# A change to a kernel

A Trainium2 kernel in raw Bass for eight cores. Each change is traced through the code before it is run; then its result is given, and at the end why.

## The inputs

From the reference program:

~~~python
kernel_name = 'mk_seq_postln_d2_jaxref_r8_f47f8d'
~~~

The reference program's inputs, by name, type and shape, before any split over the cores:

~~~text
L0_attn_x: float32 [4, 512, 256]
L0_attn_q_a_w: float32 [256, 192]
L0_attn_q_a_ln_w: float32 [192]
L0_attn_q_b_w: float32 [192, 3072]
L0_attn_kv_a_w: float32 [256, 128]
L0_attn_kv_a_ln_w: float32 [64]
L0_attn_kv_b_w: float32 [64, 4096]
L0_attn_o_w: float32 [2048, 256]
L0_ffn_gate_w: int32 [1024, 256]
L0_ffn_gate_scale: float32 [1024]
L0_ffn_up_w: int32 [1024, 256]
L0_ffn_up_scale: float32 [1024]
L0_ffn_down_w: int32 [256, 1024]
L0_ffn_down_scale: float32 [256]
L1_attn_w_qkv: float32 [256, 768]
L1_attn_w_out: float32 [256, 256]
L1_ffn_up_kernel: float32 [256, 1024]
L1_ffn_up_bias: float32 [1024]
L1_ffn_down_kernel: float32 [1024, 256]
L1_ffn_down_bias: float32 [256]
~~~

## The kernel

This version passes the check below. Parts that the changes do not touch are left out, as marked.

~~~python
from contextlib import ExitStack
import numpy as np
import concourse.bass as bass
from concourse import mybir
F32 = mybir.dt.float32
BF16 = mybir.dt.bfloat16
F32R = mybir.dt.float32r
U32 = mybir.dt.uint32
ALU = mybir.AluOpType
ACT = mybir.ActivationFunctionType
AX = mybir.AxisListType
P = 128
NCORES = 8
B, T, D = 4, 512, 256
SHARE = NCORES // B
TT = T // P
KD = D // P
H = 16
NP = H // 2
LN_EPS, RMS_EPS = 1e-5, 1e-6
NOPE, ROPE, VH, LAT, QL = 128, 64, 128, 64, 192
# ... lines 22 to 26 left out
QOFF = (0, P, 0, 0)
PT_ROW = (TT - 1) * P
# ... lines 29 to 32 left out
GH = H // GROUPS
I = 1024
KI = I // P
ZERO = 128.0
HD = D // H
OWN = P // SHARE
TO = T // SHARE
TOT = TO // P
HALF = T // 2
ROWS = 32
HG = P // ROWS
# ... lines 44 to 54 stand in the diff
NB = 2048 // BS
ROUND = 1.5 * 2.0 ** 22
FP4_MAX = 6.0
BUFS = 4
LAG0, LAG1 = 3, 4
NEG = -3.0e38
ROOT_GUESS, ROOT_STEPS = 1.835257e-20, 3
CAST_PARTS = 8
CLEAR_PARTS = 4
CAST_FROM = 4
WARM, BUSY = 10, (9, 2, 5)
C_IDENT, C_CAUSAL, C_OWNROW, C_OWNCOL, C_BF = 0, P, 2 * P, 4 * P, 4 * P + OWN
C_SEL, C_SELPAD, C_DEN, C_SIGN, C_HALF = C_BF, C_BF + OWN, C_BF + OWN + 2 * P, C_BF + OWN + 3 * P, C_BF + OWN + 3 * P + 1
C_ALL = C_HALF + 1
V_GATE, V_UP, V_BIAS, V_LNQ, V_ALL = 0, KI, 2 * KI, 3 * KI, 3 * KI + 2
# ... lines 70 to 72 left out
        self.engine, self.sem, self.n = engine, sem, 0
# ... lines 74 to 86 left out
class Prep:
    def __init__(self, sem):
# ... lines 89 to 94 left out
        self.cleared = sem("cleared")
# ... lines 96 to 125 left out
class Mla(Norm):
    def __init__(self, sem, stage):
# ... lines 128 to 146 left out
        self.scored = sem(stage + "_scored")
        self.maxed = sem(stage + "_maxed")
        self.exped = sem(stage + "_exped")
        self.probs_T = sem(stage + "_probs_T")
        self.pT_copied = [sem(stage + f"_pT{i}_copied") for i in range(3)]
        self.pv_done = sem(stage + "_pv_done")
# ... lines 153 to 168 left out
class Mha(Norm):
    def __init__(self, sem, stage):
# ... lines 171 to 178 left out
        self.q_out = sem(stage + "_q_out")
        self.k_out = sem(stage + "_k_out")
        self.v_out = sem(stage + "_v_out")
        self.q_first = sem(stage + "_q_first")
        self.q_ready = sem(stage + "_q_ready")
        self.q_apart_d = sem(stage + "_q_apart_d")
        self.q_apart_a = sem(stage + "_q_apart_a")
        self.k_first = sem(stage + "_k_first")
        self.k_ready = sem(stage + "_k_ready")
# ... lines 188 to 196 stand in the diff
        self.inverted = sem(stage + "_inverted")
        self.sums_spread = sem(stage + "_sums_spread")
        self.ctx_ready = sem(stage + "_ctx_ready")
def build(nc, w, out):
    ctx = ExitStack()
    with ctx:
        def sb(name, shape, dt=F32):
            return ctx.enter_context(nc.sbuf_tensor(name, shape, dt))
        def sem(name):
            return ctx.enter_context(nc.semaphore(name))
        consts = sb("consts", [P, C_ALL])
        consts_bf = sb("consts_bf", [P, C_BF], BF16)
        zeros_bf = sb("zeros_bf", [P, 2 * P], BF16)
# ... lines 210 to 226 left out
        ident, ident_bf = consts[:, C_IDENT:C_IDENT + P], consts_bf[:, C_IDENT:C_IDENT + P]
        causal_bf = consts_bf[:, C_CAUSAL:C_CAUSAL + P]
        ownrow_bf = consts_bf[:, C_OWNROW:C_OWNROW + 2 * P]
        owncol_bf = consts_bf[:, C_OWNCOL:C_OWNCOL + OWN]
        sel = consts[:, C_SEL:C_SEL + OWN]
# ... lines 232 to 240 left out
        arena_r = sb("arena_r", [P, 14336], F32R)
        def view(memory, at, dims):
            v = memory[:, at:at + int(np.prod(dims))]
            names = "abcd"[:len(dims)]
            if len(dims) == 1:
                return v
            return v.rearrange(f"p ({' '.join(names)}) -> p {' '.join(names)}", **dict(zip(names, dims)))
        class At:
            def __init__(self, memory, at=0):
                self.memory, self.at = memory, at
            def take(self, dims):
                v = view(self.memory, self.at, dims)
                self.at += int(np.prod(dims))
                assert self.at <= self.memory.shape[1], (self.at, dims)
                return v
        a, r = At(arena), At(arena_r)
        w_hi, w_lo = r.take([NP, 2, 2, P]), r.take([NP, 2, P])
        qn_hi, qn_lo = r.take([2, T]), r.take([2, T])
        codes_at = r.at
        codes = [r.take([KD * I]) for _ in range(3)]
        wg, wu = (codes[m].rearrange("p (k i) -> p k i", k=KD) for m in range(2))
        wd = codes[2].rearrange("p (i d) -> p i d", i=KI)
        pT_at = At(arena)
        pT = [pT_at.take([(TT + 1) * PT_ROW]) for _ in range(2)]
        a.at = pT_at.at
# ... lines 266 to 271 stand in the diff
        qkv = a.take([TT, QA])
        kaug = a.take([TT, 3 * LAT])
        kT = a.take([2, T])
        sq, qT = view(arena, a.at, [TT, QL + LAT]), a.take([2, T])
        krot, rot = view(arena, a.at, [2, TT, ROPE]), a.take([2, T])
# ... lines 277 to 282 stand in the diff
        owT = view(arena, pT_at.at, [H, D])
        f, r = At(arena), At(arena_r)
        x_parts = [r.take([KD, T]) for _ in range(2)]
        h_parts = r.take([BUFS, 2, HALF])
        w4_up, w4_down = view(arena_r, 0, [KD, I]), view(arena_r, KD * I, [KI, D])
        q_at = r.at
        gate = f.take([BUFS, HALF])
        h_whole = f.take([BUFS, HALF])
        o = At(arena, fp4_at)
        offsets = [o.take([NB, BS]) for _ in range(2)]
        r = At(arena_r, codes_at)
        xoT = f.take([KD, TO])
        x_own = f.take([TOT, D])
# ... lines 296 to 307 stand in the diff
        h_parts1 = r.take([BUFS, 2, TO])
        ctx1 = f.take([NG, TO])
        ctx1n = f.take([NG, TO])
        inverse, inverse_rows = f.take([2, TOT * HG]), f.take([2, TOT * HG, ROWS])
        newton4 = f.take([4, TT])
        assert f.at <= fp4_at
        def w4_natural(m):
            return (w4_up, w4_down)[m].rearrange("p a b -> p (a b)")
        def probs_of(hh, q):
            return probs[hh][:, sum(PROBS[:q]):sum(PROBS[:q + 1])]
        bank = [ctx.enter_context(nc.psum_tensor(f"bank{i}", [P, 512], F32)) for i in range(8)]
        qa_bank, lat_bank = (bank[2], bank[5], bank[6], bank[0]), (bank[5], bank[6], bank[0], bank[2])
# ... lines 320 to 336 stand in the diff
        block = ctx.enter_context(nc.Block())
        @block.sync
        def _(sp):
            sp.dma_start(xT[:], w["xT"]).then_inc(g.xT_loaded, 16)
            sp.dma_start(wqa, w["wqa"]).then_inc(g.qa_loaded, 16)
            sp.dma_start(wkvT[:, 0], w["wkvT"][:, 0]).then_inc(g.wk_loaded, 16)
            for i in range(GROUPS):
                sp.dma_start(wqT[:, GH * i:GH * i + GH, :], w["wqT"][:, GH * i:GH * i + GH, :]).then_inc(g.wq_loaded[i], 16)
                if i == 1:
                    sp.dma_start(prows[:], w["prows"].broadcast_to([P, R_ALL])).then_inc(g.tables_loaded, 16)
# ... lines 347 to 359 left out
            for m, name in enumerate(("fp4_up", "fp4_down")):
                sp.dma_start(fp4[m][:], w[name]).then_inc(g.fp4_loaded[m], 16)
            for to, name in ((wq1, "wq1"), (wk1, "wk1"), (wv1, "wv1"), (wo1, "wo1")):
                sp.dma_start(to[:], w[name]).then_inc(g.l1w_loaded, 16)
            for t in range(TOT):
                sp.wait_ge(f2.ln_done, t + 1)
                sp.dma_start(out[:, t, :], x_tok[:, t, :]).then_inc(stored, 16)
            sp.wait_ge(stored, 16 * TOT)
        @block.gpsimd
        def _(pool):
            pool.memset(eps[:, 0:1], LN_EPS).then_inc(g.cleared, 1)
            pool.memset(eps[:, 1:2], RMS_EPS).then_inc(g.cleared, 1)
            pool.memset(zeros_bf[:], 0.0).then_inc(g.cleared, 1)
# ... lines 373 to 375 left out
            for m, name in enumerate(("gate_codes", "up_codes", "down_codes")):
                pool.dma_start(codes[m], w[name]).then_inc(g.ints_loaded[m], 16)
            def codes_cast(part):
                m, part = divmod(part, CAST_PARTS)
                if part == 0:
                    pool.wait_ge(g.ints_loaded[m], 16)
                of = slice(part * KD * I // CAST_PARTS, (part + 1) * KD * I // CAST_PARTS)
                pool.tensor_scalar(codes[m][:, of], codes[m][:, of].bitcast(F32), -ZERO, None, ALU.add).then_inc(g.ints_cast, 1)
            for n in range(NP):
                for hh in range(2):
                    for q in range(TT):
                        pool.wait_ge(m1.inverted, 3 * (2 * n + hh) + (1, 1, 2, 3)[q])
                        probs_q = probs_of(hh, q)
                        pool.tensor_tensor(probs_q, probs_q, weight[:, hh, q:q + 1].broadcast_to([P, PROBS[q]]), ALU.mult)\
# ... lines 390 to 394 left out
            def newton(z, half, tiles, nth):
# ... lines 396 to 400 left out
                for step in range(ROOT_STEPS):
# ... lines 402 to 406 left out
                    root.did(pool.tensor_scalar(t, t, 1.5, None, ALU.add))
# ... lines 408 to 412 left out
            def fp4_round(m, step):
                blocks = fp4[m][:].rearrange("p (n k) -> p n k", k=BS)
                op, by = ((ALU.add, offsets[m]), (ALU.subtract, offsets[m]),
                          (ALU.mult, unit4[:, m, :].unsqueeze(2).broadcast_to([P, NB, BS])))[step]
# ... lines 417 to 427 left out
            pool.memset(vaug.rearrange("p a b c -> p (a b c)"), 0.0).then_inc(g.cleared, 1)
            pool.wait_ge(g.cleared, 4)
            pool.memset(vaug[:, :, :, HD:HD + 1], 1.0).then_inc(g.cleared, 1)
            newton(f1, 0, TT, 2)
            fp4_round(1, 2)
            def fp4_scale(m):
                pool.wait_ge(g.fp4_clipped, m + 1)
                blocks = fp4[m][:].rearrange("p (n k) -> p n k", k=BS)
                pool.tensor_tensor(blocks, blocks, back4[:, m, :].unsqueeze(2).broadcast_to([P, NB, BS]), ALU.mult)\
# ... lines 437 to 444 stand in the diff
                pool.tensor_copy(w4_natural(m), offsets[m].rearrange("p n k -> p (n k)")).then_inc(g.fp4_ready, 1)
        @block.tensor
        def _(pe):
            def transposed(z, source, half, ready):
                for t in (2 * half, 2 * half + 1):
                    pe.wait_ge(ready, t + 1)
                    for k in range(KD):
                        at = k * HALF + t % 2 * P
                        last = pe.transpose(bank[half][:, at:at + P], source[:, t, k * P:(k + 1) * P], ident)
                last.then_inc(z.xs_T, 1)
            def keep_busy(products):
                for _ in range(products):
                    pe.matmul(bank[2][:, 0:4 * P], ident_bf, consts_bf[:, 0:4 * P], start=True, stop=True)
            z = m1
            pe.wait_ge(g.warm, 1)
            for _ in range(WARM):
                pe.matmul(bank[7][:, :], warm_bf[:, 0:P], warm_bf, start=True, stop=True)
# ... lines 462 to 468 left out
            def latents_T(order):
                for c in order:
                    for t in range(TT):
                        src = (qkv[:, t, 0:P], qkv[:, t, P:2 * P], kaug[:, t, 0:P], kaug[:, t, LAT:3 * LAT])[c]
                        last = pe.transpose(lat_bank[c][:, t * P:(t + 1) * P], src, ident)
                    last.then_inc(z.lat_T, 1)
            pe.wait_ge(g.wk_loaded, 16)
            for i in range(GROUPS):
# ... lines 477 to 481 left out
                for h in range(GH):
                    for rows, k, of in ((slice(0, P), 0, slice(0, P)), (slice(0, QREST), 1, slice(P, QL)),
                                        (slice(QREST, P), 1, slice(P, QL))):
                        at = (k * GH + h) * LAT
                        last = pe.matmul(qfold_bank[i][rows, at:at + LAT], wqT[:, GH * i + h, of],
                                         wkvT[:, 0, GH * i + h, :], start=True, stop=True)
                last.then_inc(g.folded, 1)
            def fold_queries(to, n, r):
                pe.matmul(to[:, :], w_hi[:, n, 0, r, :], qn_hi[:, 0, :], start=True, stop=False)
                pe.matmul(to[:, :], w_hi[:, n, 0, r, :], qn_lo[:, 0, :], start=False, stop=False)
                pe.matmul(to[:, :], w_lo[:, n, r, :], qn_hi[:, 0, :], start=False, stop=False)
                pe.matmul(to[:, :], w_hi[:, n, 1, r, :], qn_hi[:, 1, :], start=False, stop=False)
                return pe.matmul(to[:, :], w_hi[0:QREST, n, 1, r, :], qn_lo[0:QREST, 1, :], start=False, stop=True)
# ... lines 495 to 501 left out
            def scores(n, hh, i, first):
                if not first:
                    pe.wait_ge(z.exped, 8 * n + 4 * hh - 4 + (2, 3, 4)[i])
# ... lines 505 to 507 left out
                for q in STEPS[i]:
                    to, wide, o = scores_bank[i], (q + 1) * P, QOFF[q]
                    pe.matmul(to[:, o:o + wide], qT[:, hh, q * P:(q + 1) * P], kT[:, hh, 0:wide], start=True, stop=False)
                    last = pe.matmul(to[:, o + q * P:o + wide], ident_bf, causal_bf, start=False, stop=True)
                last.then_inc(z.scored, 1)
            def transpose_probs(n, hh, i):
# ... lines 514 to 517 left out
                to = pT_bank[(3 * hh + i) % 2]
                for q in STEPS[i]:
                    for j in range(q + 1):
                        o = QOFF[q] + j * P
                        last = pe.transpose(to[:, o:o + P], probs_of(hh, q)[:, j * P:(j + 1) * P], ident)
                last.then_inc(z.probs_T, 1)
            def contexts(n):
# ... lines 525 to 532 left out
                last.then_inc(z.pv_done, 1)
# ... lines 534 to 544 left out
            def project(half, t, pairs):
                for c in pairs:
                    first, end = c == t % 2 == 0, c == NP - 1 and t % 2 == 1
                    last = pe.matmul(out_banks[half][:, (t % 2) * D:(t % 2 + 1) * D], ctxT[:, c, t * P:(t + 1) * P], wvo[:, c, :],
                                     start=first, stop=end)
                return last
            def head(n, hh, first=False, fold=False):
                last = (n, 0) if hh else (n - 1, 1)
                scores(n, hh, 0, first)
                if hh and n:
                    contexts(n - 1)
                for i in range(3):
                    if first:
# ... lines 558 to 568 left out
                    if first and i == 0:
                        pe.wait_ge(g.fold_lo, 6)
                    if i < 2:
                        scores(n, hh, i + 1, first)
# ... lines 573 to 580 left out
            head(0, 0, first=True, fold=True)
# ... lines 582 to 593 left out
            pe.wait_ge(z.exped, 8 * NP)
# ... lines 595 to 603 left out
            def ffn(z, halves, inputs, hidden, ups, downs, lag):
                steps = halves * KI
                for u in range(steps + lag):
# ... lines 607 to 609 left out
                    if u < steps:
                        if i == 0:
                            pe.wait_ge(z.xT_hi, half + 1 if halves == 2 else TOT)
                            pe.wait_ge(z.xT_lo, half + 1 if halves == 2 else TOT)
                        if u >= BUFS:
                            pe.wait_ge(z.h_whole, u - BUFS + 1)
                        for m, weights in enumerate(ups):
                            to = bank[2 + u % BUFS][:, m * HALF:(m + 1) * HALF]
                            for k in range(KD):
                                for part in range(2):
                                    last = pe.matmul(to, weights[:, k, i * P:(i + 1) * P],
                                                     inputs[part][:, k, half * HALF:(half + 1) * HALF],
                                                     start=(m == k == part == 0), stop=(m == len(ups) - 1 and k == KD - 1 and part == 1))
# ... lines 623 to 629 left out
                    for t in range(2):
                        for part in range(2):
                            to, first, end = (bank[6 + half], 0, 1) if halves == 2 else (bank[6 + t], t, t)
                            last = pe.matmul(to[:, t * D:(t + 1) * D],
                                             hidden[:, (u - lag) % BUFS, part, t * P:(t + 1) * P], downs[:, i, :],
                                             start=(i == part == 0 and t == first), stop=(i == KI - 1 and part == 1 and t == end))
# ... lines 636 to 642 left out
            def keys_out(half):
                for i in range(NG):
                    to = k_bank[half][i // 2][:, (i % 2) * HALF:(i % 2 + 1) * HALF]
                    for k in range(KD):
                        last = pe.matmul(to, wk1[:, k, i * P:(i + 1) * P], xT[:, k, half * HALF:(half + 1) * HALF],
# ... lines 648 to 661 left out
            for k in range(KD):
                for t in range(TT):
                    last = pe.matmul(bank[2][:, k * TO + t * OWN:k * TO + (t + 1) * OWN], x_tok[:, t, k * P:(k + 1) * P], sel,
                                     start=True, stop=True)
            last.then_inc(z.own_T, 1)
            for t in range(TOT):
                for c in range(2):
                    last = pe.matmul(bank[3][:, t * D:(t + 1) * D], selpad[:, c, :], x_tok[:, 2 * t + c, :],
# ... lines 670 to 672 left out
            for i in range(NG):
                if i % 2 == 0:
                    pe.wait_ge(z.k_ready, i // 2 + 1)
                to = q_bank[i // 2][:, (i % 2) * TO:(i % 2 + 1) * TO]
                for k in range(KD):
                    last = pe.matmul(to, wq1[:, k, i * P:(i + 1) * P], xoT[:, k, :], start=(k == 0), stop=(k == KD - 1))
                if i % 2:
                    last.then_inc(z.q_out, 1)
            pe.wait_ge(z.xT_ready, 2)
            pe.wait_ge(f1.scaled, 2)
# ... lines 683 to 724 stand in the diff
                    pe.wait_ge(z.ctx_ready, i - 1)
                for j in range(TT):
# ... lines 727 to 733 stand in the diff
                for t in range(TOT):
                    last = pe.matmul(sums1_of(i)[:, t * HG:(t + 1) * HG], ctx1[:, i, t * P:(t + 1) * P], den_rows[:, ::ROWS],
                                     start=True, stop=True)
                last.then_inc(z.sums_out, 1)
            def spread(i):
                pe.wait_ge(z.inverted, 2 * i + 2)
                for t in range(TOT):
                    last = pe.matmul(ctx1_of(i)[:, t * P:(t + 1) * P],
                                     inverse_rows[:, i % 2, t * HG:(t + 1) * HG, :].rearrange("p a b -> p (a b)"), ident,
                                     start=True, stop=True)
                last.then_inc(z.sums_spread, 1)
            pe.wait_ge(z.q_apart_d, 2)
            pe.wait_ge(z.q_apart_a, 2)
# ... lines 747 to 755 stand in the diff
                    sums_out(h // HG - 1)
                if h % HG == 3 and h > HG:
                    spread(h // HG - 1)
            weighted(NG - 1)
            def projected(groups):
                pe.wait_ge(z.ctx_ready, groups[-1] + 1)
                for t in range(TOT):
                    for i in groups:
                        last = pe.matmul(bank[t][:, 0:D], ctx1n[:, i, t * P:(t + 1) * P], wo1[:, i, :],
# ... lines 765 to 771 stand in the diff
            projected((NG - 1,))
            keep_busy(BUSY[0])
            pe.wait_ge(m2.res_done, TOT)
            for t in range(TOT):
                pe.wait_ge(m2.ln_done, t + 1)
                for k in range(KD):
                    last = pe.transpose(bank[t][:, k * P:(k + 1) * P], x_own[:, t, k * P:(k + 1) * P], ident)
                last.then_inc(f2.xs_T, 1)
                keep_busy(BUSY[t + 1])
# ... lines 781 to 783 left out
        def _(act):
            act.dma_start(params[:], w["params"]).then_inc(g.params_loaded, 16)
            copy = lambda to, src, scale=1.0: act.activation(to, src, ACT.Copy, scale=scale)
            act.preload_act_table_set("natural_log_exp_and_others")
            def inverse_deviation(z, half, tiles, nth):
                of = slice(half * tiles // 2, (half + 1) * tiles // 2)
                act.wait_ge(z.var_ready, of.stop)
                act.activation(lnv[:, of], mv[:, of, 1], ACT.Ln, bias=eps_ln).then_inc(z.ln_log, 1)
                act.wait_ge(z.ln_log, nth)
                act.activation(rstd[:, of], lnv[:, of], ACT.Exp, scale=-0.5).then_inc(z.rstd_ready, 1)
            def banked(half):
                return bank[half][:, :].rearrange("p (k t) -> p k t", k=KD)
            z = m1
            for t in range(TT):
                act.wait_ge(z.qa_out, t + 1)
                copy(qkv[:, t, :], qa_bank[t][:, 0:QA]).then_inc(z.qa_a, 1)
                for c, of in enumerate((slice(0, QL), slice(QL, QL + LAT))):
                    act.activation(sq[:, t, of], qa_bank[t][:, of], ACT.Square, accum_out=ssq[:, c, t:t + 1]).then_inc(z.sums_ready, 1)
            act.wait_ge(g.cleared, 3)
            act.wait_ge(z.sums_ready, 2 * TT)
            for c, width in enumerate((QL, LAT)):
                act.activation(lnr[:, c, :], ssq[:, c, :], ACT.Ln, bias=eps_rms, scale=1.0 / width).then_inc(z.rms_log, 1)
            act.wait_ge(z.rms_log, 2)
            act.activation(rms, lnr, ACT.Exp, scale=-0.5).then_inc(z.rms_ready, 1)
# ... lines 808 to 816 left out
            def latents_kept(order):
                for c in order:
                    act.wait_ge(z.lat_T, c + 1)
                    copy((qn_hi[:, 0, :], qn_hi[:, 1, :], kT[:, 0, :], kT[:, 1, :])[c], lat_bank[c][:, :]).then_inc(z.lat_a, 1)
# ... lines 821 to 829 left out
            def nope(n, hh):
                act.wait_ge(z.n_out, n + 1)
                if n:
                    act.wait_ge(z.scored, 6 * n - 3 + 3 * hh)
                rows = slice(0, LAT) if hh == 0 else slice(LAT, P)
                copy(qT[rows, hh, :], n_bank[rows, :]).then_inc((z.nope_A, z.nope_B)[hh], 1)
            nope(0, 0)
            nope(0, 1)
            def values_folded(i):
                act.wait_ge(g.wvo_out, i + 1)
                copy(wvo[:, 2 * i:2 * i + 2, :].rearrange("p a b -> p (a b)"), vo_bank[i][:, :]).then_inc(g.wvo_ready, 1)
            def exps(n, hh, i):
                act.wait_ge(z.maxed, 8 * n + 4 * hh + (2, 3, 4)[i])
                if n:
                    act.wait_ge(z.probs_T, 3 * (2 * n + hh - 2) + i + 1)
                    act.wait_ge(z.inverted, 3 * (2 * n + hh - 2) + i + 1)
                for q in STEPS[i]:
                    wide = (q + 1) * P
                    act.activation(probs_of(hh, q), scores_bank[i][:, QOFF[q]:QOFF[q] + wide], ACT.Exp,
                                   bias=nmax[:, hh, q:q + 1], scale=1.0, accum_out=psum[:, hh, q:q + 1]).then_inc(z.exped, 1)
            def copy_probs(n, hh):
                act.wait_ge(z.probs_T, 6 * n + 3 * hh + 1)
                banked = pT_bank[(3 * hh) % 2]
                copy(pT[hh][:, 0:2 * P], banked[:, 0:2 * P])
                copy(pT[hh][:, PT_ROW + P:PT_ROW + 2 * P], banked[:, 2 * P:3 * P]).then_inc(z.pT_copied[0], 1)
            def contexts_kept(n):
                act.wait_ge(z.pv_done, n + 1)
                copy(ctxT[:, n, :], ctx_bank[:, :]).then_inc(z.ctx_out, 1)
# ... lines 858 to 879 left out
            for part in range(CLEAR_PARTS):
                of = slice(part * H // CLEAR_PARTS, (part + 1) * H // CLEAR_PARTS)
                copy(q_apart[:, of, :], zeros_bf[:].unsqueeze(1).broadcast_to([P, H // CLEAR_PARTS, TO])).then_inc(g.apart_cleared, 1)
            inverse_deviation(m1, 0, TT, 1)
            def high_inputs(z, half, inputs):
                act.wait_ge(z.xs_T, half + 1)
                copy(inputs[0][:, :, half * HALF:(half + 1) * HALF], banked(half)).then_inc(z.xT_hi, 1)
            def high_hidden(z, u, hidden):
# ... lines 888 to 890 left out
                copy(hidden[:, u % BUFS, 0, :], h_whole[:, u % BUFS, :]).then_inc(z.h_hi, 1)
# ... lines 892 to 894 left out
            for u in range(2 * KI + 1):
                if u < 2 * KI:
                    act.wait_ge(z.h_in, u + 1)
                    act.activation(gate[:, u % BUFS, :], bank[2 + u % BUFS][:, 0:HALF], ACT.Silu,
# ... lines 899 to 905 left out
            def inputs_kept(half):
                act.wait_ge(z.xs_T, half + 1)
                copy(xT[:, :, half * HALF:(half + 1) * HALF], banked(half)).then_inc(z.xT_ready, 1)
            def keys_kept(half):
                for i in range(NG // 2):
                    act.wait_ge(z.k_out, 2 * half + i + 1)
                    copy(kA[:, 2 * i:2 * i + 2, half * HALF:(half + 1) * HALF],
                         k_bank[half][i][:, :].rearrange("p (a b) -> p a b", a=2)).then_inc(z.k_first, 1)
            def values_kept(half):
                act.wait_ge(z.v_out, half + 1)
                act.wait_ge(g.cleared, 5)
                copy(vaug[:, 2 * half:2 * half + 2, :, 0:HD],
                     v_bank[half][:, :].rearrange("p (t h d) -> p t h d", t=2, h=H)).then_inc(z.v_ready, 1)
            inputs_kept(0)
            inverse_deviation(f1, 1, TT, 1)
            keys_kept(0)
            values_kept(0)
            inputs_kept(1)
            for i in range(NG // 2):
                act.wait_ge(z.q_out, i + 1)
                act.activation(qA[:, 2 * i:2 * i + 2, :], q_bank[i][:, :].rearrange("p (a b) -> p a b", a=2), ACT.Copy,
                               scale=sign).then_inc(z.q_first, 1)
            def queries_apart(engine_copy, r):
# ... lines 929 to 958 stand in the diff
                    copy(ctx1[:, i, :], ctx1_of(i)).then_inc(z.ctx_kept, 1)
            act.wait_ge(z.pv_done, NG)
            copy(ctx1[:, NG - 1, :], ctx1_of(NG - 1)).then_inc(z.ctx_kept, 1)
            for half in range(2):
                inverse_deviation(z, half, TOT, half + 1)
            z = f2
            for t in range(TOT):
                act.wait_ge(z.xs_T, t + 1)
                copy(x_parts1[0][:, :, t * P:(t + 1) * P], bank[t][:, 0:D].rearrange("p (k c) -> p k c", k=KD)).then_inc(z.xT_hi, 1)
            act.preload_act_table_set("gelu_apprx_tanh_and_others")
            for u in range(KI + 1):
                if u < KI:
# ... lines 971 to 973 left out
                    act.activation(h_whole[:, u % BUFS, :], bank[2 + u % BUFS][:, 0:TO], ACT.Gelu_apprx_tanh,
                                   bias=params[:, V_BIAS + u:V_BIAS + u + 1]).then_inc(z.h_whole, 1)
# ... lines 976 to 978 left out
            for half in range(2):
                inverse_deviation(z, half, TOT, half + 1)
        @block.vector
        def _(dve):
            copy = dve.tensor_copy
# ... lines 984 to 991 left out
            def guess(z, half, tiles, nth):
# ... lines 993 to 995 left out
                dve.tensor_scalar(v, mv[:, of, 1], LN_EPS, None, ALU.add).then_inc(g.var_safe, 1)
# ... lines 997 to 999 left out
            def normalise(z, half, tiles, to):
# ... lines 1001 to 1003 left out
                for t in of:
                    dve.tensor_scalar(to[:, t, :], res[:, t, :], mv[:, t, 0:1], rstd[:, t:t + 1],
# ... lines 1006 to 1013 left out
            chain.did(dve.tensor_tensor(qkv[:, :, QL:QL + LAT], qkv[:, :, QL:QL + LAT],
                                        lnkv.unsqueeze(1).broadcast_to([P, TT, LAT]), ALU.mult))
# ... lines 1016 to 1020 left out
            chain.did(dve.tensor_tensor(kaug[:, :, LAT:2 * LAT], krot[:, 0], krot[:, 1], ALU.add))
            dve.wait_ge(z.rms_ready, 1)
            for o in (0, 2 * LAT):
                last = dve.tensor_tensor(kaug[:, :, o:o + LAT], qkv[:, :, QL:QL + LAT],
                                         rms[:, 1, :].unsqueeze(2).broadcast_to([P, TT, LAT]), ALU.mult)
            chain.did(last)
            chain.wait()
            chain.did(dve.tensor_tensor(qkv[:, :, QL:2 * P], qkv[:, :, P:QL],
                                        rms[:, 0, :].unsqueeze(2).broadcast_to([P, TT, QREST]), ALU.mult))
            chain.wait()
            dve.tensor_tensor(qkv[:, :, 0:QL], qkv[:, :, 0:QL], rms[:, 0, :].unsqueeze(2).broadcast_to([P, TT, QL]), ALU.mult)\
# ... lines 1032 to 1034 left out
            def fold_low(i):
                dve.wait_ge(g.fold_hi, 2 * i + 2)
                of = slice(2 * i, 2 * i + 2)
                first, second = (qfold_bank[i][:, k * GH * LAT:(k + 1) * GH * LAT].rearrange("p (a b) -> p a b", a=2)
                                 for k in range(2))
                dve.scalar_tensor_tensor(w_lo[:, of, 0, :], first, lnq_s[:, 0:1], w_hi[:, of, 0, 0, :].bitcast(F32),
# ... lines 1041 to 1054 left out
            def maxima(n, hh, i):
                dve.wait_ge(z.scored, 6 * n + 3 * hh + i + 1)
                for q in STEPS[i]:
                    o = QOFF[q]
                    dve.tensor_reduce(nmax[:, hh, q:q + 1], scores_bank[i][:, o:o + (q + 1) * P], AX.X, ALU.max,
                                      negate=True).then_inc(z.maxed, 1)
            def copy_probs(n, hh, i):
                dve.wait_ge(z.probs_T, 6 * n + 3 * hh + i + 1)
                q, = STEPS[i]
                at = q * P
                to = pT[hh][:, at:at + (q + 1) * PT_ROW].rearrange("p (j c) -> p j c", c=PT_ROW)[:, :, 0:P]
                copy(to, pT_bank[(3 * hh + i) % 2][:, 0:(q + 1) * P].rearrange("p (j c) -> p j c", c=P)).then_inc(z.pT_copied[i], 1)
            def inverses(n, hh, i):
                q = slice(STEPS[i][0], STEPS[i][-1] + 1)
                dve.wait_ge(z.exped, 8 * n + 4 * hh + q.stop)
# ... lines 1070 to 1081 left out
            def rope_sum(n, hh):
                dve.wait_ge(z.rot_chain, 3 * n + 3)
                if n:
                    dve.wait_ge(z.scored, 6 * n - 3 + 3 * hh)
                rows = slice(LAT, P) if hh == 0 else slice(0, LAT)
# ... lines 1087 to 1089 left out
            def fp4_largest(part):
                m, part = divmod(part, AMAX_PARTS)
# ... lines 1092 to 1096 left out
            def fp4_nudge(part):
                m, part = divmod(part, AMAX_PARTS)
# ... lines 1099 to 1122 left out
            def fp4_back(part):
                m, part = divmod(part, BACK_PARTS)
# ... lines 1125 to 1127 left out
            for c, rows in enumerate((P, QREST)):
                dve.wait_ge(z.lat_a, c + 1)
                dve.tensor_tensor(qn_lo[0:rows, c, :], lat_bank[c][0:rows, :], qn_hi[0:rows, c, :].bitcast(F32),
# ... lines 1131 to 1173 left out
            def low_inputs(z, half, inputs):
                of = slice(half * HALF, (half + 1) * HALF)
                dve.wait_ge(z.xT_hi, half + 1)
                dve.tensor_tensor(inputs[1][:, :, of], bank[half][:, :].rearrange("p (k t) -> p k t", k=KD),
# ... lines 1178 to 1185 left out
            for half in range(2):
                dve.wait_ge(z.proj_out, half + 1)
                of = slice(2 * half, 2 * half + 2)
                dve.tensor_tensor(res[:, of, :], out_banks[half][:, :].rearrange("p (t d) -> p t d", t=2), x_tok[:, of, :],
                                  ALU.add).then_inc(z.res_done, 1)
# ... lines 1191 to 1197 left out
            def sums(half):
                dve.wait_ge(z.h_used, (half + 1) * KI)
                of = slice(2 * half, 2 * half + 2)
                dve.tensor_tensor(res[:, of, :], bank[6 + half][:, :].rearrange("p (t d) -> p t d", t=2),
                                  down_scale.unsqueeze(1).broadcast_to([P, 2, D]), ALU.mult).then_inc(z.scaled, 1)
                dve.wait_ge(z.scaled, half + 1)
                dve.tensor_tensor(res[:, of, :], res[:, of, :], x_tok[:, of, :], ALU.add).then_inc(z.res_done, 1)
            for u in range(2 * KI + 1):
                if u < 2 * KI:
                    dve.wait_ge(z.gated, u + 1)
                    dve.scalar_tensor_tensor(h_whole[:, u % BUFS, :], bank[2 + u % BUFS][:, HALF:2 * HALF],
# ... lines 1209 to 1229 left out
            def low_keys(half):
                for i in range(NG // 2):
                    dve.wait_ge(z.k_first, 2 * half + i + 1)
                    of = (slice(None), slice(2 * i, 2 * i + 2), slice(half * HALF, (half + 1) * HALF))
                    dve.tensor_tensor(kB[of], k_bank[half][i][:, :].rearrange("p (a b) -> p a b", a=2), kA[of].bitcast(F32),
                                      ALU.subtract).then_inc(z.k_ready, 1)
            low_keys(0)
            dve.wait_ge(z.own_T, 1)
            copy(xoT.rearrange("p a b -> p (a b)"), bank[2][:, :]).then_inc(z.ownT_d, 1)
            dve.wait_ge(z.own_out, 1)
            copy(x_own.rearrange("p a b -> p (a b)"), bank[3][:, :]).then_inc(z.own_kept, 1)
            for i in range(NG // 2):
                dve.wait_ge(z.q_first, i + 1)
                dve.scalar_tensor_tensor(qA[:, 2 * i:2 * i + 2, :], q_bank[i][:, :].rearrange("p (a b) -> p a b", a=2),
                                         half_scale, qA[:, 2 * i:2 * i + 2, :].bitcast(F32), ALU.mult, ALU.add)\
                    .then_inc(z.q_ready, 1)
            dve.wait_ge(z.q_ready, 2)
            dve.wait_ge(g.apart_cleared, CLEAR_PARTS)
            for r in (0, 1):
# ... lines 1249 to 1260 stand in the diff
                dve.wait_ge(z.inverted, 2 * i + 1)
                copy(inverse_rows[:, i % 2, :, :], inverse[:, i % 2, :].unsqueeze(2).broadcast_to([P, TOT * HG, ROWS]))\
                    .then_inc(z.inverted, 1)
# ... lines 1264 to 1271 stand in the diff
                    contexts1(h // HG - 2)
                if 1 <= h <= BACK_PARTS:
                    fp4_back(h - 1)
                if h == H // 2 - 2:
                    fp4_clip(1)
                if H // 2 <= h < H // 2 + BACK_PARTS:
                    fp4_back(BACK_PARTS + h - H // 2)
            contexts1(NG - 2)
            inverses1(NG - 1)
            contexts1(NG - 1)
            for t in range(TOT):
                dve.wait_ge(z.proj_out, t + 1)
                dve.tensor_tensor(res[:, t, :], bank[t][:, 0:D], x_own[:, t, :], ALU.add).then_inc(z.res_done, 1)
                statistics(z, t, TOT)
            for half in range(2):
                normalise(z, half, TOT, x_own)
            z = f2
            for t in range(TOT):
                of = slice(t * P, (t + 1) * P)
                dve.wait_ge(z.xT_hi, t + 1)
                dve.tensor_tensor(x_parts1[1][:, :, of], bank[t][:, 0:D].rearrange("p (k c) -> p k c", k=KD),
                                  x_parts1[0][:, :, of].bitcast(F32), ALU.subtract).then_inc(z.xT_lo, 1)
            dve.tensor_tensor(x_own, x_own, down_bias.unsqueeze(1).broadcast_to([P, TOT, D]), ALU.add).then_inc(z.scaled, 1)
            for u in range(KI):
                low_hidden(z, u, h_parts1)
            for t in range(TOT):
                dve.wait_ge(z.h_used, KI + t)
                dve.wait_ge(z.scaled, 1)
                dve.tensor_tensor(res[:, t, :], bank[6 + t][:, t * D:(t + 1) * D], x_own[:, t, :], ALU.add).then_inc(z.res_done, 1)
                statistics(z, t, TOT)
            for half in range(2):
                normalise(z, half, TOT, x_tok)
# ... lines 1304 to 1312 left out
def _constants(share):
# ... lines 1314 to 1317 left out
    own = (row // OWN) * P + share * OWN + row % OWN
    c[:, C_OWNROW:C_OWNROW + 2 * P] = np.where(own >= np.arange(2 * P)[None, :], 0.0, NEG)
    c[:, C_OWNCOL:C_OWNCOL + OWN] = np.where(share * OWN + np.arange(OWN)[None, :] >= row, 0.0, NEG)
    c[:, C_SEL:C_SEL + OWN] = row == share * OWN + np.arange(OWN)[None, :]
    for h in range(2):
        c[:, C_SELPAD + h * P + h * OWN:C_SELPAD + h * P + (h + 1) * OWN] = c[:, C_SEL:C_SEL + OWN]
    c[:, C_DEN:C_DEN + P] = row == (col // ROWS) * ROWS + HD
    first = (np.arange(P) % ROWS) < HD
    c[:, C_SIGN] = np.where(first, 1.0, -1.0) * HD ** -0.5
    c[:, C_HALF] = np.where(first, 0.0, 1.0) * HD ** -0.5
# ... lines 1328 to 1330 left out
def _blocks(a):
    k, n = a.shape
    return a.reshape(k // P, P // BS, BS, n // BS, BS).transpose(1, 4, 0, 3, 2).reshape(P, -1)
def kernel(L0_attn_x, L0_attn_q_a_w, L0_attn_q_a_ln_w, L0_attn_q_b_w, L0_attn_kv_a_w, L0_attn_kv_a_ln_w,
# ... lines 1335 to 1342 left out
    q_b = np.asarray(L0_attn_q_b_w).reshape(QL, H, QH)
# ... lines 1344 to 1347 left out
    shared["wkvT"] = np.asarray(L0_attn_kv_b_w).reshape(LAT, H, 2, P).transpose(3, 2, 1, 0)
    shared["owT"] = np.asarray(L0_attn_o_w).reshape(H, VH, D).transpose(1, 0, 2)
# ... lines 1350 to 1354 left out
    columns = [np.asarray(v).reshape(KI, P).T for v in (L0_ffn_gate_scale, L0_ffn_up_scale, L1_ffn_up_bias)]
    shared["params"] = np.concatenate(columns + [np.concatenate([lnq, lnq[P:]]).reshape(2, P).T], axis=1)
    shared["prows"] = np.concatenate([np.asarray(v) for v in (L0_ffn_down_scale, L1_ffn_down_bias, L0_attn_kv_a_ln_w)])[None]
    qkv = np.asarray(L1_attn_w_qkv)
    for name, at in (("wq1", 0), ("wk1", D)):
        heads = qkv[:, at:at + D].reshape(D, H, 1, HD)
        shared[name] = _tiled(np.concatenate([heads, heads], axis=2).reshape(D, H * ROWS))
    shared["wv1"] = _tiled(qkv[:, 2 * D:])
    w_out = np.asarray(L1_attn_w_out).reshape(NG, HG, HD, D)
    padded = np.zeros((NG, HG, ROWS, D), w_out.dtype)
# ... lines 1365 to 1369 left out
    for core in range(NCORES):
# ... lines 1371 to 1376 left out
    y = nc.dram_tensor("y", [P, TOT, D], F32, kind="ExternalOutput").ap()
    build(nc, w, y)
    maps = [{"in_" + name: a for name, a in m.items()} for m in maps]
    r = _run(nc, maps, core_ids=list(range(NCORES)))
    out = np.empty((B, TT, SHARE, OWN, D), np.float32)
    for core in range(NCORES):
        batch, share = divmod(core, SHARE)
        own = r.results[core]["y"].reshape(2, OWN, TOT, D).transpose(2, 0, 1, 3)
        out[batch, :, share] = own.reshape(TT, OWN, D)
    return out.reshape(B, T, D)
~~~

## The check

Each version is built for the chip and then run in the instruction-level simulator with its race detector on. The run must end, and the outputs must be finite and agree with the reference within bounds. A version can fail by a data race, a semaphore race, a deadlock, NaN or inf, wrong values, a read of memory that it has not written, or a refusal by the build. The simulator fills memory that was never written with NaN and refuses most reads of bytes that still belong to an earlier tile. The race detector takes semaphore waits and drains, with what follows from them, as order. Queue order serves between TensorE's matmuls and transposes, except in the row-tile case below; on another engine it does not order a compute instruction's write after an earlier compute instruction's read, whatever the distance. It also counts as data races, when nothing orders them, two engines on one PSUM bank and 32-partition quadrant, reads included; two matmuls from different row tiles of one tiling mode into one bank and quadrant; and two Pool instructions in which different Q7 cores both read or both write the same 16 partitions, the cores being counted from each operand's start partition. A wait on an engine's compute instruction covers its earlier compute instructions. Most reads of SBUF or PSUM bytes last written under another tensor's name are refused, padding included.

## Change 1, to the kernel above

~~~diff
--- before.py
+++ after.py
@@ -44,11 +44,8 @@
 NG = H // HG
 KEYS = tuple(2 * P * (t + 1) for t in range(TOT))
 SPAN = tuple(TO - OWN * j for j in range(TT))
-ST_AT = ((0, 0), (0, SPAN[0]), (1, 0), (1, SPAN[2]))
-WRITTEN = SPAN[:-1] + (SPAN[-2],)
-ST_WIDE = (SPAN[0] + SPAN[1], SPAN[2] + SPAN[3])
 PT_BUFS = 2 * HG
-PT_AT = (0, SPAN[0], SPAN[0] + SPAN[1], SPAN[0] + SPAN[1] + SPAN[2])
+PT_BANK = (0, 2 * P)
 BS = 32
 AMAX_PARTS = 4
 BACK_PARTS = 4
@@ -188,9 +185,10 @@
         self.v_ready = sem(stage + "_v_ready")
         self.rows_out = sem(stage + "_rows_out")
         self.maxed = sem(stage + "_maxed")
-        self.diag_ready = sem(stage + "_diag_ready")
-        self.scored = sem(stage + "_scored")
         self.exped = sem(stage + "_exped")
+        self.probs_T = sem(stage + "_probs_T")
+        self.pT_first = sem(stage + "_pT_first")
+        self.pT_second = sem(stage + "_pT_second")
         self.pv_done = sem(stage + "_pv_done")
         self.ctx_kept = sem(stage + "_ctx_kept")
         self.sums_out = sem(stage + "_sums_out")
@@ -266,6 +264,7 @@
         ctxT = a.take([NP, T])
         wvo = a.take([NP, D])
         fp4_at = a.at
+        o_end = fp4_at + 2 * NB * BS + PT_BUFS * TT * TO + 2 * sum(KEYS)
         probs = [a.take([sum(PROBS)]) for _ in range(2)]
         ctab, stab = a.take([TT, ROPE]), a.take([TT, ROPE])
         crow, srow = a.take([T]), a.take([T])
@@ -277,6 +276,7 @@
         wqa = a.take([KD, QA])
         wkvT = a.take([2, H, LAT])
         wr = a.take([2, NP, P])
+        assert o_end <= a.at
         nmax, psum, weight, ssq, lnr, rms = (a.take([2, TT]) for _ in range(6))
         amax, steps4, floor4, unit4, back4 = (a.take([2, NB]) for _ in range(5))
         wqT = view(arena, 0, [H, QL])
@@ -296,12 +296,10 @@
         qA = r.take([NG, TO])
         kA, kB = r.take([NG, T]), r.take([NG, T])
         vaug = f.take([TT, H, ROWS])
-        pT1 = [o.take([sum(SPAN)]) for _ in range(PT_BUFS)]
+        pT1 = [o.take([TT, TO]) for _ in range(PT_BUFS)]
+        probs1 = [o.take([sum(KEYS)]) for _ in range(2)]
         nmax1 = f.take([2, TOT])
-        diag = r.take([2, TO + OWN])
-        ones = r.take([P])
         q_apart = view(arena_r, q_at, [H, TO])
-        queries = view(arena_r, q_at, [H * TO + OWN])
         assert q_at + H * TO <= codes_at
         r = At(arena_r, q_at)
         x_parts1 = [r.take([KD, TO]) for _ in range(2)]
@@ -320,17 +318,17 @@
         qfold_bank, vo_bank = (bank[3], bank[4], bank[1], bank[7]), (bank[3], bank[4], bank[7], bank[3])
         scores_bank, pT_bank, fold_bank, n_bank, ctx_bank = bank[0:3], bank[3:5], bank[5], bank[6], bank[7]
         out_banks = (bank[6], bank[1])
-        rows_bank = (bank[0], bank[1])
-        st_bank = ((bank[2], bank[3]), (bank[4], bank[5]))
         k_bank, q_bank, v_bank = ((bank[6], bank[4]), (bank[0], bank[7])), (bank[6], bank[4]), (bank[5], bank[6])
         def ctx1_of(i):
             return bank[6 + i % 2][:, 0:TO]
         def sums1_of(i):
             return bank[6 + i % 2][:, TO:TO + TOT * HG]
-        def rows_of(t):
-            return rows_bank[t][:, 0:KEYS[t]]
-        def st_of(h, part):
-            return st_bank[h % 2][part][:, 0:ST_WIDE[part]]
+        def rows_of(h, t):
+            return bank[0][:, h % 2 * KEYS[0]:(h % 2 + 1) * KEYS[0]] if t == 0 else bank[1 + h % 2][:, :]
+        def pT1_of(h, t):
+            return bank[3][:, h % 2 * 2 * P:(h % 2 + 1) * 2 * P] if t == 0 else bank[4 + h % 2][:, :]
+        def probs1_of(h, t):
+            return probs1[h % 2][:, sum(KEYS[:t]):sum(KEYS[:t + 1])]
         g = Prep(sem)
         m1, f1, m2, f2 = Mla(sem, "mla"), Ffn(sem, "ffn0"), Mha(sem, "mha"), Ffn(sem, "ffn1")
         stored = sem("stored")
@@ -437,8 +435,6 @@
                     .then_inc(g.fp4_step[m], 1)
             fp4_scale(0)
             pool.wait_ge(f1.scaled, 2)
-            pool.tensor_scalar(ones, zeros_bf[:, 0:P], 1.0, None, ALU.add).then_inc(g.cleared, 1)
-            pool.tensor_copy(diag[:, :, TO:TO + OWN], zeros_bf[:, 0:2 * OWN].rearrange("p (a b) -> p a b", a=2)).then_inc(g.cleared, 1)
             fp4_scale(1)
             for m in range(2):
                 pool.wait_ge(g.fp4_rounded, BACK_PARTS * (m + 1))
@@ -683,42 +679,23 @@
             keys_out(1)
             pe.wait_ge(z.q_ready, 1)
             values_out(1)
-            def rows(h):
-                if h:
-                    pe.wait_ge(z.maxed, TOT * h)
-                for t in range(TOT):
-                    to = rows_of(t)
-                    pe.matmul(to, q_apart[:, h, t * P:(t + 1) * P], kA[:, h // HG, 0:KEYS[t]], start=True, stop=False)
-                    pe.matmul(to[:, KEYS[t] - 2 * P:KEYS[t]], ident_bf, ownrow_bf, start=False, stop=True)\
-                      .then_inc(z.rows_out, 1)
-            def columns(h):
+            def rows(h, t):
                 if h >= 2:
-                    pe.wait_ge(z.exped, 2 * (h - 1))
-                for first, (wide, narrow) in enumerate(((0, TT - 1), (1, TT - 2))):
-                    for keys in (kA, kB):
-                        for j in (wide, narrow):
-                            bank_j, at = ST_AT[j]
-                            pe.matmul(st_bank[h % 2][bank_j][:, at:at + WRITTEN[j]], keys[:, h // HG, j * P:(j + 1) * P],
-                                      queries[:, h * TO + j * OWN:h * TO + j * OWN + WRITTEN[j]],
-                                      start=(first == 0 and keys is kA), stop=False)
-                for part in range(2):
-                    to = st_bank[h % 2][part]
-                    apart = SPAN[2 * part]
-                    pe.matmul(to[:, 0:2 * apart].rearrange("p (a b) -> p a b", a=2)[:, :, 0:OWN], ident_bf,
-                              owncol_bf.unsqueeze(1).broadcast_to([P, 2, OWN]), start=False, stop=False)
-                if h + 1 < H:
-                    rows(h + 1)
-                pe.wait_ge(z.diag_ready, TOT * (h + 1))
-                wide, narrow = st_bank[h % 2]
-                for j in (0, 1):
-                    last = pe.matmul(wide[:, ST_AT[j][1]:ST_AT[j][1] + SPAN[j]], ones, diag[:, h % 2, j * OWN:TO],
-                                     start=False, stop=j == 1)
-                last.then_inc(z.scored, 1)
-                start = diag[:, h % 2, 2 * OWN:]
-                both = bass.AP(start.tensor, start.offset, [list(start.ap[0]), [OWN, 2], [1, SPAN[2]]])
-                pe.matmul(narrow[:, 0:2 * SPAN[2]], ones, both, start=False, stop=True).then_inc(z.scored, 1)
+                    pe.wait_ge(z.exped, TOT * (h - 2) + t + 1)
+                to = rows_of(h, t)
+                for keys in (kA, kB):
+                    pe.matmul(to, q_apart[:, h, t * P:(t + 1) * P], keys[:, h // HG, 0:KEYS[t]], start=keys is kA, stop=False)
+                pe.matmul(to[:, KEYS[t] - 2 * P:KEYS[t]], ident_bf, ownrow_bf, start=False, stop=True).then_inc(z.rows_out, 1)
+            def transpose_rows(h, t):
+                pe.wait_ge(z.exped, TOT * h + t + 1)
+                if h >= 2:
+                    pe.wait_ge((z.pT_first, z.pT_second)[t], h - 1)
+                for j in range(2 * t + 2):
+                    last = pe.transpose(pT1_of(h, t)[:, j * P:(j + 1) * P], probs1_of(h, t)[:, j * P:(j + 1) * P], ident)
+                last.then_inc(z.probs_T, 1)
             def weighted(i):
-                pe.wait_ge(z.exped, 2 * HG * (i + 1))
+                pe.wait_ge(z.pT_first, HG * (i + 1))
+                pe.wait_ge(z.pT_second, HG * (i + 1))
                 pe.wait_ge(z.v_ready, 2)
                 pe.wait_ge(z.k_ready, 4)
                 if i >= 2:
@@ -727,7 +704,7 @@
                     for r in range(HG):
                         h = HG * i + r
                         last = pe.matmul(ctx1_of(i)[ROWS * r:ROWS * r + ROWS, j * OWN:TO], vaug[:, j, h, :],
-                                         pT1[h % PT_BUFS][:, PT_AT[j]:PT_AT[j] + SPAN[j]], start=(j == 0), stop=(j == TT - 1))
+                                         pT1[h % PT_BUFS][:, j, j * OWN:TO], start=(j == 0), stop=(j == TT - 1))
                 last.then_inc(z.pv_done, 1)
             def sums_out(i):
                 pe.wait_ge(z.ctx_kept, i + 1)
@@ -747,9 +724,15 @@
             pe.wait_ge(z.k_ready, 3)
             pe.wait_ge(z.own_kept, 1)
             pe.wait_ge(z.v_ready, 1)
-            rows(0)
+            rows(0, 0)
+            rows(0, 1)
             for h in range(H):
-                columns(h)
+                if h + 1 == H // 2:
+                    pe.wait_ge(z.k_ready, 4)
+                for t in range(TOT):
+                    if h + 1 < H:
+                        rows(h + 1, t)
+                    transpose_rows(h, t)
                 if h % HG == 0 and h:
                     weighted(h // HG - 1)
                 if h % HG == 2 and h > HG:
@@ -765,7 +748,7 @@
                                          start=(i == 0), stop=(i == NG - 1))
                     if i == NG - 1:
                         last.then_inc(z.proj_out, 1)
-            pe.wait_ge(z.maxed, TOT * H)
+            pe.wait_ge(z.exped, TOT * H)
             projected(range(NG - 1))
             sums_out(NG - 1)
             spread(NG - 1)
@@ -929,30 +912,26 @@
                 of = slice(ROWS * r, ROWS * r + ROWS)
                 return engine_copy(q_apart.rearrange("p (i r) t -> p i r t", r=HG)[of, :, r, :], qA[of, :, :].bitcast(F32))
             act.wait_ge(z.q_ready, 2)
-            act.wait_ge(g.cleared, 7)
             act.wait_ge(g.apart_cleared, CLEAR_PARTS)
             for r in (2, 3):
                 queries_apart(copy, r).then_inc(z.q_apart_a, 1)
             keys_kept(1)
             values_kept(1)
-            def maxima_apart(h):
+            def exps1(h, t):
+                act.wait_ge(z.maxed, TOT * h + t + 1)
                 if h >= 2:
-                    act.wait_ge(z.scored, 2 * (h - 1))
+                    act.wait_ge(z.probs_T, TOT * (h - 2) + t + 1)
+                act.activation(probs1_of(h, t), rows_of(h, t), ACT.Exp, bias=nmax1[:, h % 2, t:t + 1]).then_inc(z.exped, 1)
+            for t in range(TOT):
+                exps1(0, t)
+            for h in range(H):
                 for t in range(TOT):
-                    act.wait_ge(z.maxed, TOT * h + t + 1)
-                    copy(diag[:, h % 2, t * P:(t + 1) * P], ident, nmax1[:, h % 2, t:t + 1]).then_inc(z.diag_ready, 1)
-            def exps1(h, part):
-                act.wait_ge(z.scored, 2 * h + part + 1)
+                    if h + 1 < H:
+                        exps1(h + 1, t)
+                act.wait_ge(z.probs_T, TOT * h + 2)
                 if h >= PT_BUFS:
                     act.wait_ge(z.pv_done, (h - PT_BUFS) // HG + 1)
-                at = PT_AT[2 * part]
-                act.activation(pT1[h % PT_BUFS][:, at:at + ST_WIDE[part]], st_of(h, part), ACT.Exp).then_inc(z.exped, 1)
-            maxima_apart(0)
-            for h in range(H):
-                exps1(h, 0)
-                if h + 1 < H:
-                    maxima_apart(h + 1)
-                exps1(h, 1)
+                copy(pT1[h % PT_BUFS][:, :, P:2 * P], pT1_of(h, 1).rearrange("p (j c) -> p j c", j=TT)).then_inc(z.pT_second, 1)
                 if h % HG == 1 and h > HG:
                     i = h // HG - 1
                     act.wait_ge(z.pv_done, i + 1)
@@ -1249,12 +1228,14 @@
                 of = slice(ROWS * r, ROWS * r + ROWS)
                 copy(q_apart.rearrange("p (i r) t -> p i r t", r=HG)[of, :, r, :], qA[of, :, :].bitcast(F32)).then_inc(z.q_apart_d, 1)
             low_keys(1)
-            def maxima1(h):
-                for t in range(TOT):
-                    dve.wait_ge(z.rows_out, TOT * h + t + 1)
-                    if h >= 2:
-                        dve.wait_ge(z.diag_ready, TOT * (h - 1))
-                    dve.tensor_reduce(nmax1[:, h % 2, t:t + 1], rows_of(t), AX.X, ALU.max, negate=True).then_inc(z.maxed, 1)
+            def maxima1(h, t):
+                dve.wait_ge(z.rows_out, TOT * h + t + 1)
+                dve.tensor_reduce(nmax1[:, h % 2, t:t + 1], rows_of(h, t), AX.X, ALU.max, negate=True).then_inc(z.maxed, 1)
+            def copy_first(h):
+                dve.wait_ge(z.probs_T, TOT * h + 1)
+                if h >= PT_BUFS:
+                    dve.wait_ge(z.pv_done, (h - PT_BUFS) // HG + 1)
+                copy(pT1[h % PT_BUFS][:, 0:2, 0:P], pT1_of(h, 0).rearrange("p (j c) -> p j c", j=2)).then_inc(z.pT_first, 1)
             def inverses1(i):
                 dve.wait_ge(z.sums_out, i + 1)
                 dve.reciprocal(inverse[:, i % 2, :], sums1_of(i)).then_inc(z.inverted, 1)
@@ -1264,8 +1245,14 @@
             def contexts1(i):
                 dve.wait_ge(z.sums_spread, i + 1)
                 dve.tensor_tensor(ctx1n[:, i, :], ctx1[:, i, :], ctx1_of(i), ALU.mult).then_inc(z.ctx_ready, 1)
+            for t in range(TOT):
+                maxima1(0, t)
             for h in range(H):
-                maxima1(h)
+                if h + 1 < H:
+                    maxima1(h + 1, 0)
+                copy_first(h)
+                if h + 1 < H:
+                    maxima1(h + 1, 1)
                 if h % HG == 3 and h > HG:
                     inverses1(h // HG - 1)
                 if h % HG == 0 and h > HG:
~~~

### Trace

**Step 1. The diff, hunk by hunk.**
- Constants: `ST_AT`, `WRITTEN`, `ST_WIDE` and `PT_AT` go; `PT_BANK` comes.
- Semaphores of `Mha`: `diag_ready` and `scored` go; `probs_T`, `pT_first` and `pT_second` come.
- Arena: `o_end` is computed and asserted against `a.at`; `pT1` becomes eight `[TT, TO]` tiles; `probs1` is new; `diag`, `ones` and `queries` go.
- Banks: `rows_of(h, t)` uses bank 0 by halves (t=0) or bank 1/2 (t=1). `pT1_of(h, t)` uses bank 3 by halves or bank 4/5.
- Pool: the two instructions that filled `ones` and `diag` go, with their `g.cleared` increments.
- TensorE: `rows`, `transpose_rows`, the waits and the pT1 operand of `weighted`, the head loop, and the wait before `projected`.
- ScalarE: the `g.cleared` wait for 7 goes; `exps1` now reads rows; a copy into pT1 is added.
- VectorE: `maxima1(h, t)`, `copy_first`, and the new loop.

**Step 2. Space.** Does the enlarged `o` region fit? TO=256, TOT=2, OWN=64, TT=4, KEYS=(256, 512), NB=64 and PT_BUFS=8. The region is 2·64·32 = 4096, plus 8·1024 = 8192, plus 2·768 = 1536: 13824 elements past `fp4_at`. The takes between `fp4_at` and the assert depend on `PROBS` and `QA`, whose definitions are left out. If `PROBS[q]` is (q+1)·128, `probs` takes 2560. With QA = 192+64+64 = 320 the takes are 2560+512+1024+1280+768+1024+1024+1024+640+2048+2048 = 13952 elements, 128 (512 bytes) to spare. QA=320 matches a query latent, a key latent and a 64-wide rope key, but the definition is not printed. The assert likely holds; it cannot be proved from the printed lines. The tiles `nmax` to `back4` lie above that `a.at`, so they are not overwritten.

**Step 3. Is pT1 written before it is read?** `weighted` reads `pT1[...][:, j, j*OWN:TO]`: columns 0:256, 64:256, 128:256 and 192:256 for j=0..3. `copy_first` writes j=0,1 columns 0:128, and the ScalarE copy writes all four j at 128:256. Every read column is covered. `exped` orders the transposes after the writes of `probs1`, which are exactly KEYS[t] wide. This closes.

**Step 4. Values and flags.** Row tile t takes keys 0:KEYS[t] from kA, then kB, then the mask over the last 256 columns. `start=keys is kA` is true only for the first matmul. The three matmuls of one (h, t) are adjacent on TensorE, so no other `first_mm` in bank 0 falls between them. The bank-wide clearing of bits the Trainium skill describes for PSUM therefore does not break a sum. Masked scores near -3e38 give an exponential of zero. Values close.

**Step 5. Keys.** Heads 0 to 7 use groups 0 and 1, covered by `k_ready` 3. `rows(8, ...)` is issued when h+1 = 8, just after the wait for 4. Closed.

**Step 6. Do the new waits form a cycle?** At h=0 TensorE issues rows(1,0), transposes (0,0) after `exped` 1, then rows(1,1), then transposes (0,1) after `exped` 2. VectorE does maxima(1,0), copy_first(0), maxima(1,1). ScalarE does exps(1,0), exps(1,1), then the second copy for head 0, which needs `probs_T` 2. exps(1,1) needs maxima(1,1), which needs rows(1,1) and copy_first(0); copy_first(0) needs only `probs_T` 1, and TensorE raises that before rows(1,1). At h=8 copy_first asks for `pv_done` 1, and `weighted(0)` was issued at h=4. At h=15 no further rows are issued, and transposes (15,0) need `exped` 31, which exps(15,0) gave. No cycle is seen in the printed loops.

**Step 7. Buffer reuse by address.** rows(2,0) waits for `exped` 1, so exps(0,0) has finished with half 0 of bank 0. exps(2,0) waits for `probs_T` 1 before rewriting `probs1[0]`. The overwrite of `nmax1[h % 2]` for head 2 follows rows(2,t), which followed exps(0,t). Transposes (2,0) wait for `pT_first` 1. By address the double buffers are guarded.

**Step 8. Are they guarded by bank?** Question: can TensorE write one half of bank 0 while another engine reads the other half? `rows_of(h, 0)` is `bank[0][:, h % 2 * KEYS[0]:...]`: head 0 has columns 0:256 and head 1 has 256:512 of the same 2 KiB bank, both on all 128 partitions.

TensorE runs:
- `rows(0, 0)`: bank 0, raises `rows_out` to 1.
- `rows(0, 1)`: bank 1, raises it to 2.
- h=0, t=0: `rows(h + 1, t)`, that is `rows(1, 0)`: bank 0, raises it to 3.

The only wait in `rows` is under `if h >= 2`, so rows(1,0) waits for nothing after the setup waits. The `h + 1 == H // 2` wait applies only at h=7.

VectorE runs `maxima1(0, 0)`: `dve.wait_ge(z.rows_out, TOT * h + t + 1)`, that is 1, then a `tensor_reduce` over bank 0, columns 0:256. That wait orders the read after rows(0,0) only. Nothing orders it before or after the write by rows(1,0). exps(0,0) on ScalarE likewise waits only for `maxed` 1 and reads bank 0 with no order against rows(1,0).

The Trainium skill's PSUM page states that a different address in the same bank and quadrant still collides, and that the guard must be by bank and quadrant. The check counts this pair as a data race. The finding stands.

**Step 9. Does it persist, and elsewhere?** Middle trip, h=5: rows(6,0) waits for `exped` 2·4+1 = 9, which is exps(4,0). The reads of bank 0 by maxima(5,0) and exps(5,0) need not be done. VectorE against ScalarE is open too: maxima(1,0) waits for `rows_out` 3 while exps(0,0) waits for `maxed` 1; both read bank 0 with no order between them.

Bank 3: transposes (1,0) wait for `exped` 3. VectorE issues maxima(1,0) before copy_first(0), so `exped` 3 can arrive without copy_first(0) having read half 0. `pT_first` is waited for only from h=2. The bank 3 write can overlap that read.

The t=1 tiles alternate between whole banks 1/2 and 4/5, so they do not have this fault.

**Step 10. Removed waits.** The `g.cleared` wait for 7 goes together with both increments that reached it, and the remaining printed waits ask for 3, 4 and 5. The final `exped` wait for 32 follows the last read of the rows banks, since each exponential comes after its maximum. Closed.

**Step 11. Weighing.** The space assert depends on left-out constants and probably holds. Buffers, values and progress close. The first fault is in bank 0: the write of rows(1,0) is unordered against the read of maxima1(0,0), on every schedule, from head 1 onward; bank 3 repeats the pattern. The forecast is a data race by PSUM bank conflict.

Verdict before the run: it fails with a data race (chance of passing: 4 in 100).

### Result

The version failed with a data race.

~~~text
PsumBankConflict: PSUM bank conflict (core 0): DVE READ(bank0) and the earlier PE WRITE(bank0) both use PSUM bank 0, partitions 0-31, and nothing orders them: the earlier instruction is PE instruction #823 and engine DVE is only synchronized with PE instructions through #817.
Prior Instruction I-1475 :  PE Matmult out=[dt.float32@bank0_set+256:[[512, 128], [1, 256]]] in=[dt.bfloat16@consts_bf_set+256:[[576, 128], [1, 256]], dt.bfloat16@consts_bf_set:[[576, 128], [1, 128]]] start_tensor_calc=False stop_tensor_calc=True tile_size=(128, 128) tile_position=(0, 0)  update:S[mha_rows_out]++1
Current Instruction I-3320 : DVE TensorReduce wait:S[mha_rows_out]>=1 out=[dt.float32@arena_set+5120:[[25988, 128], [1, 1]]] in=[dt.float32@bank0_set:[[512, 128], [1, 256]]] op=AluOpType.max axis=AxisListType.X negate=True  update:S[mha_maxed]++1
~~~

## Trying a fix

Steps 8 and 9 found it: PE #823, I-1475, is the mask matmul of `rows(1, 0)` at `bank0_set+256`; DVE I-3320 is `maxima1(0, 0)`, released by `rows_out` 1 and synchronized only through #817. Banks 0 and 3 need the preceding head's readers waited for; banks 1/2 and 4/5 alternate already.

~~~diff
--- before.py
+++ after.py
@@ -681,6 +681,6 @@
             values_out(1)
             def rows(h, t):
-                if h >= 2:
-                    pe.wait_ge(z.exped, TOT * (h - 2) + t + 1)
+                if h > t:
+                    pe.wait_ge(z.exped, TOT * (h - 1 - t) + t + 1)
                 to = rows_of(h, t)
                 for keys in (kA, kB):
@@ -689,6 +689,6 @@
             def transpose_rows(h, t):
                 pe.wait_ge(z.exped, TOT * h + t + 1)
-                if h >= 2:
-                    pe.wait_ge((z.pT_first, z.pT_second)[t], h - 1)
+                if h > t:
+                    pe.wait_ge((z.pT_first, z.pT_second)[t], h - t)
                 for j in range(2 * t + 2):
                     last = pe.transpose(pT1_of(h, t)[:, j * P:(j + 1) * P], probs1_of(h, t)[:, j * P:(j + 1) * P], ident)
~~~

`rows(h, 0)` now follows `exps1(h - 1, 0)`, hence its maximum, which also separates VectorE and ScalarE in bank 0. `transpose_rows(h, 0)` follows `copy_first(h - 1)`. Both producers depend only on TensorE work already issued, including `pv_done` 1 from head 4, so no cycle appears. The t=1 counts are unchanged. What remains is a hidden fault: the arena reuse under `probs1` or numeric bounds, neither reached yet. Passing is likely. Chance of passing: 88 in 100.

The patched version passed the check.

The run confirms that these waits satisfy the check, on progress and values too; it was not a run on a chip. The patch cures the bank 0 fault. The bank 3 wait was not tested alone. Given up is the overlap of `rows(h + 1, 0)` with head h's bank 0 readers, and the same in bank 3, so the halves no longer act as double buffers there. The loop over heads already uses all eight banks, with 6 and 7 taken by `ctx1_of` and `sums1_of`.

## Why change 1 failed

The deciding rule, on the Trainium skill's PSUM page, is that two engines on one bank and 32-partition quadrant need an order even at disjoint columns. The page measured such a write and read as an error with wrong data when they met in time; this version was not run on a chip. Before the change, `rows(h)` waited for `maxed`, `TOT * h`, so every earlier maximum was done.

The trace in hindsight. Step 8 decided it, naming the pair, the bank and the missing wait. Step 2 rested on the left-out `PROBS` and `QA`; the failing version was built and reached the simulator, so its assert held. Step 9's two further faults, bank 3 and the VectorE read of bank 0 against the ScalarE read, were not reported. The patched version orders both: `transpose_rows(h, 0)` waits for `pT_first` at `h`, and `rows(h, 0)` waits for the preceding head's exponential. Its pass also supports steps 3 to 6 on coverage, values, keys and progress, since it changes only two waits, making both stricter for t = 0.

To carry over. When double buffers are packed as two halves of one PSUM bank, check for an order between every access to one half and any other engine's access to the other half on the same 32-partition quadrant, reads against reads included, since the bank and quadrant collide whatever the columns.
